# A change to a kernel

A Trainium2 kernel in raw Bass. Each change is traced through the code before it is run; then its result is given, and at the end why.

## The inputs

From the reference program:

~~~python
kernel_name = 'mk_xattn_seq_d2_seqx_r4_71c1c6'
~~~

The reference program's inputs, by name, type and shape:

~~~text
x: float32 [16, 256, 512]
ctx_2048: float32 [16, 256, 512]
mask_Bx1x2048_bf1: bool [16, 1, 512]
L0_xattn_Wq: float32 [256, 256]
L0_xattn_bq: float32 [256]
L0_xattn_Wk: float32 [256, 256]
L0_xattn_bk: float32 [256]
L0_xattn_Wv: float32 [256, 256]
L0_xattn_bv: float32 [256]
L1_xattn_Wq: float32 [32, 256]
L1_xattn_bq: float32 [32]
L1_xattn_Wk: float32 [32, 256]
L1_xattn_bk: float32 [32]
L1_xattn_Wv: float32 [256, 256]
L1_xattn_bv: float32 [256]
~~~

## The kernel

This version passes the check below. Parts that the changes do not touch are left out, as marked.

~~~python
import concourse.bass as bass
from concourse import mybir
from contextlib import ExitStack
B, C, T = 16, 256, 512
HEADS, D = 16, 16
D1 = 32
P = 128
CH = C // P
KB = T // P
HALF = HEADS // 2
# ... lines 11 to 25 stand in the diff
    ("q", 0): -69, ("q", 1): -66, ("k", 0): -57, ("k", 1): -44, ("v", 0): -14, ("shift", 0): -10, ("shift", 1): 5,
    ("k2", 0): 42, ("v2", 0): 46, ("v2", 1): 46, ("q2", 0): 55, ("s2", 0): 59, ("s2", 1): 63, ("t2", 0): 66,
    ("t2", 1): 67, ("o2", 0): 70, ("o2", 1): 74,
    "load q": -76, "load k": -75, "load maskrow 0": -47, "load maskrow 1": -29, "load v": -17, "load x": 32,
    "load ctx 1": 19, "mask": 35, "copy den": 37, "x sums 0": 40, "x sums 1": 42, "mean^2": 46, "sqrt": 50,
    "scale 0": 65, "result": 78,
    "v^2 0": -11, "v^2 1": -7, "mask x 0": 37, "mask x 1": 38, "mean 0": 43, "mean 1": 44, "var 0": 47, "var 1": 48,
    "invert": 40, "stats": 44, "ex2": 45, "clamp": 50, "x scale": 51, "x shift": 52, "x mask": 52, "scale 1": 64,
    "store q": -63, "store k": -42, "stack 0": -42, "stack 1": -28, "shift 0": -8, "shift 1": 10, "compact 0": 21,
# ... lines 35 to 56 left out
def index(d):
    return d if isinstance(d, int) else d.times(1, 0)
def exists(d):
    return not isinstance(d, int) or 0 <= d < B
def due(b, t, when):
    if t != when % STEPS:
        return None
    d = b - when // STEPS
    return d if exists(d) else None
# ... lines 66 to 71 left out
def ring_place(kind, d, n):
    if isinstance(d, int):
        return PLACE[kind, d, n]
    return JOBS.index((kind, OFFSET[kind, n], n)) % RING
def ring_before(b, kind, off, n):
    if isinstance(b, int):
        at = SEQUENCE.index((kind, b + off, n)) - RING
        return SEQUENCE[at] if at >= 0 else None
    at = JOBS.index((kind, off, n)) - RING
# ... lines 81 to 95 stand in the diff
            return ctx.enter_context(nc.sbuf_tensor(name, shape, dt))
        def sem(name):
            return ctx.enter_context(nc.semaphore(name))
        class Tally:
            def __init__(self, name, per):
                self.sem, self.per = sem(name), per
            def after(self, d, n):
                return self.sem, (max(d * self.per + n, 0) if isinstance(d, int) else d.times(self.per, n))
        turns = sem("turns")
        wq_sb, wk_sb = sb("wq_sb", [P, CH, C], fp32), sb("wk_sb", [P, CH, C], fp32)
        wv_sb, w1v_sb = sb("wv_sb", [P, CH, C], fp32), sb("w1v_sb", [P, CH, C], fp32)
        w1q_sb, w1k_sb = sb("w1q_sb", [P, CH, P], fp32), sb("w1k_sb", [P, CH, P], fp32)
        bq_sb, bk_sb = sb("bq_sb", [P, CH], fp32), sb("bk_sb", [P, CH], fp32)
        b1q_sb, b1k_sb = sb("b1q_sb", [P, 1], fp32), sb("b1k_sb", [P, 1], fp32)
        bv_sb, b1v_sb = sb("bv_sb", [P, C], fp32), sb("b1v_sb", [P, C], fp32)
# ... lines 111 to 123 stand in the diff
        mean, ex2 = sb("mean", [P, CH, T], fp32), sb("ex2", [P, CH, T], fp32)
        mask_b8, mask_b = sb("mask_b8", [P, T], mybir.dt.uint8), sb("mask_b", [P, T], fp32)
        stats, spread = sb("stats", [P, 16], fp32), sb("spread", [P, CH], fp32)
        x1 = sb("x1", [P, CH, T], fp32)
        q2, k2 = sb("q2", [P, T], fp32r), sb("k2", [P, T], fp32r)
        values2 = sb("values2", [P, KB, C], fp32)
        probs2, probs2T = sb("probs2", [P, KB, T], fp32), sb("probs2T", [P, KB, T], fp32)
# ... lines 131 to 155 stand in the diff
        result_out = Tally("result_out", 16)
        made = {k: Tally(f"made_{k}", n) for k, n in dict(
            st=STEPS, mx=STEPS, q=2, k=2, v=1, shift=2, k2=1, v2=2, q2=1, s2=2, t2=2, o2=2).items()}
# ... lines 159 to 175 stand in the diff
        stat_steps = Tally("stat_steps", 6)
        spread_done, std_done = Tally("spread_done", 1), Tally("std_done", 1)
        mean_made, ex2_made = Tally("mean_made", 2), Tally("ex2_made", 2)
        mean_squared, var_made, var_clamped = Tally("mean_squared", 1), Tally("var_made", 2), Tally("var_clamped", 1)
        x_scaled, x_shifted, x1_made = Tally("x_scaled", 2), Tally("x_shifted", 2), Tally("x1_made", 2)
        q2_hi, k2_hi = Tally("q2_hi", 1), Tally("k2_hi", 1)
        max2_done, sum2_inv, probs2_made = Tally("max2_done", 2), Tally("sum2_inv", 1), Tally("probs2_made", 2)
        def slot(kind, d, n):
            return ring[:, ring_place(kind, d, n)]
# ... lines 185 to 194 left out
        def _(sp):
            for dst, src, into in ((wq_sb, wqT, wq_in), (wk_sb, wkT, wk_in)):
                sp.dma_start(dst[:, :, :], src.rearrange("(c p) o -> p c o", p=P)).then_inc(into, 16)
            for dst, src, into in ((bq_sb, bq, wq_in), (bk_sb, bk, wk_in)):
                sp.dma_start(dst[:, :], src).then_inc(into, 16)
            sp.dma_start(mask_u8[:, :], mask_in).then_inc(mask_u8_in, 16)
            sp.wait_ge(wk_in, 32)
            for dst, src in ((wv_sb, wvT), (w1v_sb, w1vT), (w1q_sb, w1qT), (w1k_sb, w1kT)):
                sp.dma_start(dst[:, :, :], src.rearrange("(c p) o -> p c o", p=P)).then_inc(weights_in, 16)
            for dst, src in ((b1q_sb, b1q), (b1k_sb, b1k)):
# ... lines 205 to 214 stand in the diff
                sp.sem_inc(turns, 1)
                sp.wait_ge(*stack_in[half].after(d, 0))
                sp.sem_inc(turns, 1)
# ... lines 218 to 252 stand in the diff
                                     raw[g % 2][32 * i + D * m:32 * i + D * m + D, :])\
                            .then_inc(moments_in[g % 2].sem, 16)
            def pack_denominators(d):
                sp.wait_ge(*den_copied.after(d, 1))
                sp.sem_inc(turns, 1)
                sp.wait_ge(*den_out.after(d, 0))
# ... lines 259 to 265 stand in the diff
                sp.wait_ge(*inv_out.after(d, 0))
                sp.dma_start(dens[:, :], den_dram.rearrange("h (c t) -> (h c) t", t=HEADS * T // P))\
                    .then_inc(den_in.sem, 16)
            def spread_inverses(d):
# ... lines 270 to 272 left out
                sp.dma_start(inv_dram.rearrange("h (c t) -> (h c) t", t=HEADS * T // P), dens[:, :])\
# ... lines 274 to 327 left out
        def _(pe):
# ... lines 329 to 336 left out
            def project(dst, w, cols, data, start_stop=True):
                for c in range(CH):
                    last = nc.tensor.matmul(dst, w[:, c, cols], data[:, c, :], start=(c == 0), stop=(c == CH - 1))
                return last
            def project_T(dst, data, w, blocks):
                for j, kb in enumerate(blocks):
                    for c in range(CH):
                        last = nc.tensor.matmul(dst[:, j // 2, (j % 2) * C:(j % 2) * C + C],
# ... lines 345 to 347 left out
            def filler(b, kind, off, n):
                d = b + off
                ps = claim(b, kind, off, n)
                if kind == "q":
                    pe.wait_ge(*xq_in.after(d, 16))
                    last = project(ps[:, 0, :], wq_sb, slice(n * P, n * P + P), xs)
                elif kind == "k":
                    pe.wait_ge(*ctxk_in.after(d, 16))
                    last = project(ps[:, 0, :], wk_sb, slice(n * P, n * P + P), ctx_k)
                elif kind == "v":
                    pe.wait_ge(*ctxv_in.after(d, 16))
# ... lines 359 to 365 stand in the diff
                elif kind == "v2":
                    last = project_T(ps, ctx_v, w1v_sb, range(2 * n, 2 * n + 2))
                elif kind == "q2":
                    pe.wait_ge(*x1_made.after(d, 2))
                    last = project(ps[:, 0, :], w1q_sb, slice(0, P), x1)
                elif kind == "s2":
                    pe.wait_ge(*q2_made.after(d, 1))
                    pe.wait_ge(*k2_made.after(d, 1))
                    for j in range(2):
                        nb = 2 * n + j
                        last = nc.tensor.matmul(ps[:, j, :], q2[:, nb * P:nb * P + P], k2[:, :], start=True, stop=True)
                elif kind == "t2":
                    pe.wait_ge(*probs2_made.after(d, 2))
                    for j in range(2):
                        for nb in range(KB):
                            mb = 2 * n + j
                            last = nc.tensor.transpose(ps[:, j, nb * P:nb * P + P],
                                                       probs2[:, nb, mb * P:mb * P + P], ident[:, :])
                elif kind == "o2":
                    pe.wait_ge(*probs2T_made.after(d, 2))
                    pe.wait_ge(*v2_made.after(d, 2))
                    for mb in range(KB):
                        last = nc.tensor.matmul(ps[:, 0, :], values2[:, mb, n * P:n * P + P], probs2T[:, mb, :],
# ... lines 389 to 408 stand in the diff
                    pe.wait_ge(*maskrow_in[0].after(b + 2, 0))
# ... lines 410 to 435 stand in the diff
                    last = nc.tensor.matmul(den[32 * i:32 * i + 32, :], pick[:, sub // 2, :], pairs[sub % 2][:, i, :],
                                            start=(sub == 0), stop=(sub == SUBS - 1))
                last.then_inc(den_done.sem, 1)
            def body(b, p):
                if b == FIRST + 1:
# ... lines 441 to 464 stand in the diff
            iterations(pe, body)
# ... lines 466 to 480 stand in the diff
                if isinstance(d, int) and d == 0:
                    act.wait_ge(ones_made, ONES)
# ... lines 483 to 491 stand in the diff
                    d = due(b, t, when)
                    if d is not None:
                        load_maskrow(d, parity(p, when), half)
                d = due(b, t, AT["load x"])
                if d is not None:
                    if exists(d + 3):
                        act.wait_ge(*made["q"].after(d + 3, 2))
                    act.dma_start(xs[:, :, :], rows(x_in, d)).then_inc(xr_in.sem, 16)
                    act.dma_start(mask_b8[:, :], mask_in[index(d), :].partition_broadcast(P)).then_inc(mask_in_.sem, 16)
                d = due(b, t, AT["load k"])
                if d is not None and not (isinstance(d, int) and d == 0):
                    act.wait_ge(*made["k"].after(d - 1, 2))
                    act.dma_start(ctx_k[:, :, :], rows(ctx_in, d)).then_inc(ctxk_in.sem, 16)
                d = due(b, t, AT["load q"])
                if d is not None and not (isinstance(d, int) and d == 0):
                    act.wait_ge(*x_scaled.after(d - 4, 2))
                    act.dma_start(xs[:, :, :], rows(x_in, d)).then_inc(xq_in.sem, 16)
                d = due(b, t, AT["load ctx 1"])
                if d is not None:
                    if exists(d + 1):
                        act.wait_ge(*made["v"].after(d + 1, 1))
                    act.dma_start(ctx_v[:, :, :], rows(ctx_in, d)).then_inc(ctx1_in.sem, 16)
                d = due(b, t, AT["load v"])
                if d is not None:
                    if exists(d - 2):
                        act.wait_ge(*made["k2"].after(d - 2, 1))
                        act.wait_ge(*made["v2"].after(d - 2, 2))
                    act.dma_start(ctx_v[:, :, :], rows(ctx_in, d)).then_inc(ctxv_in.sem, 16)
                d = due(b, t, AT["result"])
                if d is not None:
                    act.wait_ge(*result_made.after(d, 2))
                    act.dma_start(rows(out, d), x1[:, :, :]).then_inc(result_out.sem, 16)
            def exp2(d, n):
# ... lines 525 to 527 left out
                for nb in (2 * n, 2 * n + 1):
                    nc.scalar.activation(probs2[:, nb, :], slot("s2", d, n)[:, nb % 2, :], ACT.Exp,
                                         bias=stats2[:, 0, nb:nb + 1], accum_out=stats2[:, 1, nb:nb + 1])\
# ... lines 531 to 537 left out
            def copy_moments(d, g):
                act.wait_ge(*att_done.after(d, 2 * g + 2))
                act.wait_ge(*moments_in[g % 2].after(d, 16 * 2 * GROUP * (g // 2)))
                nc.scalar.activation(raw[g % 2][:, :], att[:, :], ACT.Copy).then_inc(att_copied.sem, 1)
            def part_1(n, kind, d, half, bias):
                act.wait_ge(*made[kind].after(d, half + 1))
                if half == 0:
                    if n == 0:
                        act.wait_ge(*parts_out[1].after(d, 0))
                    else:
# ... lines 548 to 556 stand in the diff
            act.wait_ge(wk_in, 32)
            def body(b, p):
                for t in range(STEPS):
                    if exists(b):
                        exp(b, t)
                    loads(b, p, t)
                    for g in range(HEADS // GROUP):
                        d = due(b, t, 8 * g + 10)
                        if d is not None:
                            copy_moments(d, g)
                    d = due(b, t, AT["copy den"])
                    if d is not None:
# ... lines 569 to 579 stand in the diff
                        for nb in range(2):
                            last = nc.scalar.activation(probs2[:, nb, :], probs2[:, nb, :], ACT.Copy,
                                                        scale=stats2[:, 2, nb:nb + 1])
                        last.then_inc(probs2_made.sem, 1)
                    d = due(b, t, AT["mask"])
                    if d is not None:
                        act.wait_ge(*mask_in_.after(d, 16))
                        nc.scalar.activation(mask_b[:, :], mask_b8[:, :], ACT.Copy, accum_out=stats[:, 0:1])\
# ... lines 588 to 610 left out
                    for kind, off, n in FILLERS[t]:
# ... lines 612 to 621 left out
                        elif kind == "k2":
                            act.wait_ge(*made["k2"].after(b + off, 1))
# ... lines 624 to 626 left out
                        elif kind == "q2":
                            act.wait_ge(*made["q2"].after(b + off, 1))
                            act.wait_ge(*made["s2"].after(b + off - 1, 2))
                            nc.scalar.activation(q2[:, :], slot("q2", b + off, 0)[:, 0, :], ACT.Identity, bias=b1q_sb[:, :])\
                                .then_inc(q2_hi.sem, 1)
            iterations(act, body)
            act.wait_ge(*result_out.after(B, 0))
        @block.gpsimd
        def _(pool):
            nc.gpsimd.memset(ident[:, :], 0.0).then_inc(consts, 1)
            pool.wait_ge(consts, 1)
# ... lines 638 to 665 stand in the diff
                        if d is not None:
                            pool.wait_ge(*v_biased.after(d, 1))
                            cols = slice(HEADS * 2 * half, HEADS * 2 * half + HEADS * 2)
                            v = values[parity(p, when)][:, :, :, :].rearrange("p k h e -> p (k h) e")
                            nc.gpsimd.tensor_tensor(out=v[:, cols, D:2 * D], in0=v[:, cols, 0:D], in1=v[:, cols, 0:D],
                                                    op=ALU.mult).then_inc(v_squared.sem, 1)
                        d = due(b, t, AT[f"mask x {half}"])
                        if d is not None:
                            pool.wait_ge(*mask_ready.after(d, 1))
                            pool.wait_ge(*xr_in.after(d, 16))
                            nc.gpsimd.tensor_tensor(out=xs[:, half, :], in0=xs[:, half, :], in1=mask_b[:, :],
                                                    op=ALU.mult).then_inc(x_masked.sem, 1)
                        d = due(b, t, AT[f"mean {half}"])
                        if d is not None:
                            pool.wait_ge(*moments_in[0].after(d + 1, 0))
                            pool.wait_ge(*moments_in[1].after(d + 1, 0))
                            pool.wait_ge(*inv_in.after(d, 16 * CH))
                            nc.gpsimd.tensor_tensor(out=mean[:, half, :], in0=mean[:, half, :], in1=inv_den[:, half, :],
                                                    op=ALU.mult).then_inc(mean_made.sem, 1)
                        d = due(b, t, AT[f"var {half}"])
                        if d is not None:
                            pool.wait_ge(*mean_squared.after(d, 1))
                            pool.wait_ge(*ex2_made.after(d, 2))
                            nc.gpsimd.tensor_tensor(out=ex2[:, half, :], in0=ex2[:, half, :], in1=square[:, half, :],
                                                    op=ALU.subtract).then_inc(var_made.sem, 1)
                    d = due(b, t, AT["x mask"])
                    if d is not None:
# ... lines 693 to 699 stand in the diff
            nc.vector.memset(pick[:, :, :], 0.0).then_inc(pick_cleared, 1)
            dve.wait_ge(pick_cleared, 1)
            for g in range(SUBS // 2):
# ... lines 703 to 728 stand in the diff
                ps = slot("v", d, 0)
                for kb in range(KB):
                    last = nc.vector.tensor_tensor(
                        out=dst[:, kb, :, 0:D],
                        in0=ps[:, kb // 2, (kb % 2) * C:(kb % 2) * C + C].rearrange("p (h d) -> p h d", d=D),
                        in1=bv_sb[:, :].rearrange("p (h d) -> p h d", d=D), op=ALU.add)
                last.then_inc(v_biased.sem, 1)
            def add_value2_bias(d, n):
                dve.wait_ge(*made["v2"].after(d, n + 1))
                if n == 0:
                    dve.wait_ge(*made["o2"].after(d - 1, 2))
                nc.vector.tensor_tensor(out=values2[:, 2 * n:2 * n + 2, :],
                                        in0=slot("v2", d, n)[:, 0, :].rearrange("p (k c) -> p k c", k=2),
                                        in1=b1v_sb[:, :].unsqueeze(1).to_broadcast([P, 2, C]),
                                        op=ALU.add).then_inc(v2_made.sem, 1)
            def shift_rows(d, half):
                ps = slot("shift", d, half)[0:32, 0, 0:P]
                dve.wait_ge(*made["shift"].after(d, half + 1))
# ... lines 747 to 759 stand in the diff
                nc.vector.reciprocal(s[:, 1:2], s[:, 0:1]).then_inc(stat_steps.sem, 1)
                dve.wait_ge(*stat_steps.after(d, 1))
                dve.wait_ge(*x_sum.after(d, 2))
                nc.vector.tensor_scalar(s[:, 6:8], s[:, 2:4], s[:, 1:2], None, ALU.mult).then_inc(stat_steps.sem, 1)
                dve.wait_ge(*x_sumsq.after(d, 2))
                dve.wait_ge(*stat_steps.after(d, 2))
                nc.vector.tensor_tensor(out=s[:, 8:10], in0=s[:, 6:8], in1=s[:, 6:8], op=ALU.mult)\
                    .then_inc(stat_steps.sem, 1)
                dve.wait_ge(*stat_steps.after(d, 3))
                nc.vector.scalar_tensor_tensor(out=s[:, 10:12], in0=s[:, 4:6], scalar=s[:, 1:2], in1=s[:, 8:10],
                                               op0=ALU.mult, op1=ALU.subtract).then_inc(stat_steps.sem, 1)
# ... lines 771 to 773 left out
            def split_q2(d):
                ps = slot("q2", d, 0)[:, 0, :]
# ... lines 776 to 779 left out
            def split_k2(d):
                ps = slot("k2", d, 0)[:, 0, :]
                dve.wait_ge(*k2_hi.after(d, 1))
                for lo in (32, 96):
                    last = nc.vector.scalar_tensor_tensor(
                        out=k2[lo:lo + 32, :], in0=ps[lo:lo + 32], scalar=b1k_sb[lo:lo + 32, :],
                        in1=k2[lo:lo + 32, :].bitcast(fp32), op0=ALU.add, op1=ALU.subtract)
                last.then_inc(k2_made.sem, 1)
            def body(b, p):
                for t in range(STEPS):
                    if exists(b + 1):
# ... lines 791 to 797 stand in the diff
                        if d is not None:
                            dve.wait_ge(*made["s2"].after(d, n + 1))
                            nc.vector.reduce_max(stats2[:, 0, 2 * n:2 * n + 2], slot("s2", d, n), axis=AX.X,
                                                 negate=True).then_inc(max2_done.sem, 1)
# ... lines 802 to 806 left out
                    if d is not None:
                        dve.wait_ge(*moments_in[0].after(d + 1, 0))
                        dve.wait_ge(*moments_in[1].after(d + 1, 0))
                        dve.wait_ge(*inv_in.after(d, 16 * CH))
                        for half in range(CH):
                            nc.vector.tensor_tensor(out=ex2[:, half, :], in0=ex2[:, half, :], in1=inv_den[:, half, :],
                                                    op=ALU.mult).then_inc(ex2_made.sem, 1)
# ... lines 814 to 822 left out
                    if d is not None:
# ... lines 824 to 827 left out
                        for half in range(CH):
                            nc.vector.scalar_tensor_tensor(out=x1[:, half, :], in0=xs[:, half, :],
                                                           scalar=stats[:, 6 + half:7 + half], in1=ex2[:, half, :],
                                                           op0=ALU.subtract, op1=ALU.mult).then_inc(x_scaled.sem, 1)
                    d = due(b, t, AT["x shift"])
                    if d is not None:
                        dve.wait_ge(*stat_steps.after(d, 6))
                        for half in range(CH):
                            dve.wait_ge(*x_scaled.after(d, half + 1))
                            nc.vector.scalar_tensor_tensor(out=x1[:, half, :], in0=x1[:, half, :],
                                                           scalar=stats[:, 12 + half:13 + half], in1=mean[:, half, :],
                                                           op0=ALU.mult, op1=ALU.add).then_inc(x_shifted.sem, 1)
                    d = due(b, t, AT["x mask"])
                    if d is not None:
                        dve.wait_ge(*x_shifted.after(d, 2))
                        nc.vector.tensor_tensor(out=x1[:, 1, :], in0=x1[:, 1, :], in1=mask_b[:, :],
                                                op=ALU.mult).then_inc(x1_made.sem, 1)
                    d = due(b, t, AT["scale 1"])
                    if d is not None:
                        dve.wait_ge(*exp2_done.after(d, KB))
                        nc.vector.reciprocal(stats2[:, 2, :], stats2[:, 1, :]).then_inc(sum2_inv.sem, 1)
                        dve.wait_ge(*sum2_inv.after(d, 1))
                        for nb in range(2, KB):
                            last = nc.vector.tensor_scalar(probs2[:, nb, :], probs2[:, nb, :], stats2[:, 2, nb:nb + 1],
                                                           None, ALU.mult)
                        last.then_inc(probs2_made.sem, 1)
                    for kind, off, n in FILLERS[t]:
# ... lines 855 to 861 left out
                        elif kind == "v":
                            dve.wait_ge(*att_done.after(d - 2, SUBS))
# ... lines 864 to 872 left out
                        elif kind == "o2":
                            dve.wait_ge(*made["o2"].after(d, n + 1))
                            nc.vector.tensor_tensor(out=x1[:, n, :], in0=slot("o2", d, n)[:, 0, :], in1=x1[:, n, :],
                                                    op=ALU.add).then_inc(result_made.sem, 1)
# ... lines 877 to 902 left out
~~~

## The check

Each version is built for the chip and then run in the instruction-level simulator with its race detector on. The run must end, and the outputs must be finite and agree with the reference within bounds. A version can fail by a data race, a semaphore race, a deadlock, NaN or inf, wrong values, a read of memory that it has not written, or a refusal by the build. The simulator fills memory that was never written with NaN and refuses most reads of bytes that still belong to an earlier tile. The race detector takes semaphore waits and drains, with what follows from them, as order. Queue order serves between TensorE's matmuls and transposes, except in the row-tile case below; on another engine it does not order a compute instruction's write after an earlier compute instruction's read, whatever the distance. It also counts as data races, when nothing orders them, two engines on one PSUM bank and 32-partition quadrant, reads included; two matmuls from different row tiles of one tiling mode into one bank and quadrant; and two Pool instructions in which different Q7 cores both read or both write the same 16 partitions, the cores being counted from each operand's start partition. A wait on an engine's compute instruction covers its earlier compute instructions. Most reads of SBUF or PSUM bytes last written under another tensor's name are refused, padding included.

## Change 1, to the kernel above

~~~diff
--- before.py
+++ after.py
@@ -11,15 +11,16 @@
 STEPS = 2 * HEADS
 GROUP = 4
 SUBS = STEPS // GROUP
-PARTS = 3
-Q_PARTS = (0, 1, 0, 1, 0, 2)
-K_PARTS = (0, 0, 1, 1, 2, 0)
+PARTS = 2
+Q_PARTS = (0, 1, 0)
+K_PARTS = (0, 0, 1)
+STRIP = 64
 ROW_MASK = D * len(Q_PARTS)
 ROW_MAX = ROW_MASK + 1
 ROWS = ROW_MAX + PARTS
+PAIRS = GROUP // 2
 SCALE = 1.0 / float(D) ** 0.5
 MASKED = 3.0e38
-TWO_BF16_ONES = 1.0 + 0x3F80 * 2.0 ** -23
 EPS = 1e-5
 RING = 3
 AT = {
@@ -81,15 +82,15 @@
     k, o, m = JOBS[at]
     return k, (b + o if at >= 0 else b - 1 + o), m
 def build(nc, x_in, ctx_in, mask_in, wqT, bq, wkT, bk, wvT, bv, w1qT, b1q, w1kT, b1k, w1vT, b1v, out):
-    fp32, bf16, fp32r = mybir.dt.float32, mybir.dt.bfloat16, mybir.dt.float32r
+    fp32, fp32r = mybir.dt.float32, mybir.dt.float32r
     ALU, ACT, AX = mybir.AluOpType, mybir.ActivationFunctionType, mybir.AxisListType
-    parts_dram = [[nc.dram_tensor(f"parts_{n}{p}", (PARTS, C, T), bf16, kind="Internal").ap()
+    parts_dram = [[nc.dram_tensor(f"parts_{n}{p}", (PARTS, C, T), fp32, kind="Internal").ap()
                    for p in range(2)] for n in "qk"]
-    shift_dram = [[nc.dram_tensor(f"shift_{h}{p}", (PARTS, HALF * KB, P), bf16, kind="Internal").ap()
+    shift_dram = [[nc.dram_tensor(f"shift_{h}{p}", (PARTS, HALF * KB, P), fp32, kind="Internal").ap()
                    for p in range(2)] for h in range(2)]
     den_dram = nc.dram_tensor("den_dram", (HEADS, T), fp32, kind="Internal").ap()
     inv_dram = nc.dram_tensor("inv_dram", (HEADS, T), fp32, kind="Internal").ap()
-    maskrow_dram = nc.dram_tensor("maskrow", (B, HEADS * T), bf16, kind="Internal").ap()
+    maskrow_dram = nc.dram_tensor("maskrow", (B, T), fp32, kind="Internal").ap()
     ctx = ExitStack()
     with ctx:
         def sb(name, shape, dt):
@@ -111,13 +112,13 @@
         ident, pick = sb("ident", [P, P], fp32), sb("pick", [P, SUBS // 2, 32], fp32)
         xs, ctx_k = sb("xs", [P, CH, T], fp32), sb("ctx_k", [P, CH, T], fp32)
         ctx_v = sb("ctx_v", [P, CH, T], fp32)
-        split, rest = sb("split", [P, CH, PARTS, T], bf16), sb("rest", [P, T], fp32)
-        q_stack = [sb(f"q_stack{p}", [P, HEADS, T], bf16) for p in range(2)]
-        k_stack = [sb(f"k_stack{p}", [P, HEADS, T], bf16) for p in range(2)]
-        row_max = sb("row_max", [P, 2, HALF * KB], fp32)
-        neg_max, neg_rest = sb("neg_max", [32, PARTS, P], bf16), sb("neg_rest", [32, P], fp32)
+        split = sb("split", [P, CH, PARTS, T], fp32r)
+        q_stack = [sb(f"q_stack{p}", [P, HALF, T], fp32r) for p in range(2)]
+        k_stack = [sb(f"k_stack{p}", [P, HALF, T], fp32r) for p in range(2)]
+        row_max = sb("row_max", [P, 2, 2, HALF // 2 * KB], fp32)
+        neg_max = sb("neg_max", [32, PARTS, P], fp32r)
         values = [sb(f"values{p}", [P, KB, HEADS, 2 * D], fp32) for p in range(2)]
-        probs = [sb(f"probs{p}", [P, GROUP, 2, T], fp32) for p in range(2)]
+        probs = [sb(f"probs{p}", [P, 2, GROUP, T], fp32) for p in range(2)]
         pairs = [sb(f"pairs{p}", [P, GROUP, T], fp32) for p in range(2)]
         raw = [sb(f"raw{p}", [P, T], fp32) for p in range(2)]
         den_rows, dens = sb("den_rows", [P, T], fp32), sb("dens", [P, HEADS * T // P], fp32)
@@ -131,25 +132,25 @@
         stats2 = sb("stats2", [P, 3, KB], fp32)
         mask_u8 = raw[0][0:B, 0:T // 4].bitcast(mybir.dt.uint8)
         mask_f = probs[1][0:B, 0, 0, :]
-        maskrow = probs[0][0:B, :, :, :].rearrange("p a b t -> p (a b t)").bitcast(bf16)[:, 0:HEADS * T]
         inv_den, square = probs2[:, 0:CH, :], probs2[:, CH:2 * CH, :]
         ring = ctx.enter_context(nc.psum_tensor("ring", [P, RING, 2, T], fp32))
         att = ctx.enter_context(nc.psum_tensor("att", [P, T], fp32))
         den = ctx.enter_context(nc.psum_tensor("den", [P, T], fp32))
         pick_cleared = sem("pick_cleared")
-        ONES = SUBS // 2 + len(k_stack)
+        ONES = SUBS // 2 + 2 * len(k_stack)
+        CONSTS = 2 + 2 * len(q_stack)
         wq_in, wk_in, mask_u8_in = sem("wq_in"), sem("wk_in"), sem("mask_u8_in")
         WEIGHTS = 16 * 8
         weights_in, consts, ones_made, mask_scaled = sem("weights_in"), sem("consts"), sem("ones_made"), sem("mask_scaled")
-        maskrow_made, maskrow_out = sem("maskrow_made"), sem("maskrow_out")
+        maskrow_out = sem("maskrow_out")
         xq_in, xr_in = Tally("xq_in", 16), Tally("xr_in", 16)
         ctxk_in, ctxv_in, ctx1_in = Tally("ctxk_in", 16), Tally("ctxv_in", 16), Tally("ctx1_in", 16)
         mask_in_ = Tally("mask_in_", 16)
         parts_out = [Tally(f"parts_out_{n}", 32) for n in "qk"]
-        stack_in = [Tally(f"stack_in{h}", 16 * 2 * len(Q_PARTS)) for h in range(2)]
-        maskrow_in = [Tally(f"maskrow_in{h}", 16) for h in range(2)]
+        stack_in = [Tally(f"stack_in{h}", 16 * 4 * len(Q_PARTS)) for h in range(2)]
+        maskrow_in = [Tally(f"maskrow_in{h}", 32) for h in range(2)]
         shift_out = [Tally(f"shift_out{h}", 16) for h in range(2)]
-        shift_in = [Tally(f"shift_in{h}", 16) for h in range(2)]
+        shift_in = [Tally(f"shift_in{h}", 32) for h in range(2)]
         moments_in = [Tally(f"moments_in{n}", 16 * HEADS) for n in range(2)]
         den_out, den_in = Tally("den_out", 16 * GROUP), Tally("den_in", 16)
         inv_out, inv_in = Tally("inv_out", 16), Tally("inv_in", 16 * CH)
@@ -159,17 +160,15 @@
         att_done, den_done = Tally("att_done", SUBS), Tally("den_done", SUBS)
         exp_done, max_done = Tally("exp_done", STEPS), Tally("max_done", STEPS)
         rest_made = [Tally(f"rest_made_{n}", 2) for n in "qk"]
-        v_biased, shift_rest = Tally("v_biased", 1), Tally("shift_rest", 2)
+        v_biased = Tally("v_biased", 1)
         k2_made, v2_made, q2_made = Tally("k2_made", 1), Tally("v2_made", 2), Tally("q2_made", 1)
         exp2_done, probs2T_made, result_made = Tally("exp2_done", KB), Tally("probs2T_made", 2), Tally("result_made", 2)
+        part1 = [Tally(f"part1_{n}", 2) for n in "qk"]
+        neg1, neg2 = Tally("neg1", 2), Tally("neg2", 2)
         FREED = dict(st=(exp_done, 1), mx=(max_done, 1), q=(rest_made[0], 1), k=(rest_made[1], 1),
-                     v=(v_biased, 1), shift=(shift_rest, 1), k2=(k2_made, 1), v2=(v2_made, 1),
+                     v=(v_biased, 1), shift=(neg2, 1), k2=(k2_made, 1), v2=(v2_made, 1),
                      q2=(q2_made, 1), s2=(exp2_done, 2), t2=(probs2T_made, 1), o2=(result_made, 1))
-        part1 = [Tally(f"part1_{n}", 2) for n in "qk"]
-        part2 = [Tally(f"part2_{n}", 2) for n in "qk"]
-        part3 = [Tally(f"part3_{n}", 2) for n in "qk"]
-        neg1, neg2, neg3 = Tally("neg1", 2), Tally("neg2", 2), Tally("neg3", 2)
-        v_squared, pair_done = Tally("v_squared", 2), Tally("pair_done", STEPS)
+        v_squared, pair_done = Tally("v_squared", 2), Tally("pair_done", SUBS * PAIRS)
         att_copied, den_copied, inv_made = Tally("att_copied", 4), Tally("den_copied", 1), Tally("inv_made", 1)
         mask_ready, x_masked = Tally("mask_ready", 1), Tally("x_masked", 2)
         x_sum, x_sumsq = Tally("x_sum", 2), Tally("x_sumsq", 2)
@@ -205,10 +204,10 @@
                 sp.dma_start(dst[:, :], src).then_inc(weights_in, 16)
             for dst, src in ((bv_sb, bv), (b1v_sb, b1v)):
                 sp.dma_start(dst[:, :], src.partition_broadcast(P)).then_inc(weights_in, 16)
-            sp.wait_ge(consts, 4)
+            sp.wait_ge(consts, CONSTS)
             sp.wait_ge(ones_made, ONES)
-            sp.wait_ge(maskrow_made, HEADS)
-            sp.dma_start(maskrow_dram, maskrow).then_inc(maskrow_out, 16)
+            sp.wait_ge(mask_scaled, 1)
+            sp.dma_start(maskrow_dram, mask_f).then_inc(maskrow_out, 16)
             sp.wait_ge(maskrow_out, 16)
             def load_stack(d, p, half):
                 sp.wait_ge(*made["st"].after(d - 2, 16 * half + 16))
@@ -218,35 +217,38 @@
                 sp.wait_ge(*parts_out[0].after(d, 32))
                 sp.sem_inc(turns, 1)
                 sp.wait_ge(*parts_out[1].after(d, 32))
-                here = slice(half * HALF, half * HALF + HALF)
+                here = slice(half * HALF // 2, half * HALF // 2 + HALF // 2)
                 for n, (stack, order) in enumerate(((q_stack[p], Q_PARTS), (k_stack[p], K_PARTS))):
-                    for j, part in enumerate(order):
-                        src = parts_dram[n][p][part, half * P:half * P + P, :]
-                        sp.dma_start(stack[D * j:D * j + D, here, :], src.rearrange("(h d) t -> d h t", d=D))\
-                            .then_inc(stack_in[half].sem, 16)
+                    for a in range(2):
+                        for j, part in enumerate(order):
+                            row, ch = STRIP * a + D * j, P * a + P // 2 * half
+                            src = parts_dram[n][p][part, ch:ch + P // 2, :]
+                            sp.dma_start(stack[row:row + D, here, :].bitcast(fp32),
+                                         src.rearrange("(h d) t -> d h t", d=D)).then_inc(stack_in[half].sem, 16)
             def load_shift(d, p, half):
-                sp.wait_ge(*neg3.after(d, half + 1))
+                sp.wait_ge(*neg2.after(d, half + 1))
                 sp.sem_inc(turns, 1)
                 sp.wait_ge(*shift_out[half].after(d, 0))
-                sp.dma_start(shift_dram[half][p].rearrange("s r i -> r s i"), neg_max[:, :, :])\
+                sp.dma_start(shift_dram[half][p].rearrange("s r i -> r s i"), neg_max[:, :, :].bitcast(fp32))\
                     .then_inc(shift_out[half].sem, 16)
                 sp.wait_ge(*shift_out[half].after(d, 16))
                 sp.sem_inc(turns, 1)
                 sp.wait_ge(*shift_in[half].after(d, 0))
-                sp.dma_start(q_stack[p][ROW_MAX:ROWS, half * HALF:(half + 1) * HALF, :],
-                             shift_dram[half][p].rearrange("s (h q) i -> s h (q i)", q=KB))\
-                    .then_inc(shift_in[half].sem, 16)
+                for a in range(2):
+                    src = shift_dram[half][p][:, 16 * a:16 * a + 16, :]
+                    sp.dma_start(q_stack[p][STRIP * a + ROW_MAX:STRIP * a + ROWS, 4 * half:4 * half + 4, :].bitcast(fp32),
+                                 src.rearrange("s (h q) i -> s h (q i)", q=KB)).then_inc(shift_in[half].sem, 16)
             def store_parts(n, d, p):
                 for half in range(2):
-                    sp.wait_ge(*part3[n].after(d, half + 1))
+                    sp.wait_ge(*rest_made[n].after(d, half + 1))
                     sp.dma_start(parts_dram[n][p][:, half * P:half * P + P, :].rearrange("s p t -> p s t"),
-                                 split[:, half, :, :]).then_inc(parts_out[n].sem, 16)
+                                 split[:, half, :, :].bitcast(fp32)).then_inc(parts_out[n].sem, 16)
             def compact(d, g):
                 sp.wait_ge(*att_copied.after(d, g + 1))
                 sp.sem_inc(turns, 1)
                 sp.wait_ge(*x_shifted.after(d, 0))
                 for i in range(GROUP):
-                    head = GROUP * g + i
+                    head = HALF * (i % 2) + PAIRS * g + i // 2
                     row = D * (head % HALF)
                     for m, dst in enumerate((mean, ex2)):
                         sp.dma_start(dst[row:row + D, head // HALF, :],
@@ -259,7 +261,7 @@
                 sp.sem_inc(turns, 1)
                 sp.wait_ge(*den_in.after(d, 0))
                 for i in range(GROUP):
-                    sp.dma_start(den_dram.rearrange("(g i) t -> i g t", i=GROUP)[i],
+                    sp.dma_start(den_dram.rearrange("(a g c) t -> c a g t", a=2, c=2)[i // 2, i % 2],
                                  den_rows[32 * i:32 * i + HEADS // GROUP, :]).then_inc(den_out.sem, 16)
                 sp.wait_ge(*den_out.after(d, 16 * GROUP))
                 sp.sem_inc(turns, 1)
@@ -359,7 +361,7 @@
                     last = project_T(ps, ctx_v, wv_sb, range(KB))
                 elif kind == "shift":
                     pe.wait_ge(*max_done.after(d, 16 * n + 16))
-                    last = nc.tensor.transpose(ps[0:32, 0, 0:P], row_max[:, n, :], ident[:, :])
+                    last = nc.tensor.transpose(ps[0:32, 0, 0:P], row_max[:, n, :, :].rearrange("p a r -> p (a r)"), ident[:, :])
                 elif kind == "k2":
                     pe.wait_ge(*ctx1_in.after(d, 16))
                     last = project(ps[:, 0, :], w1k_sb, slice(0, P), ctx_v)
@@ -389,20 +391,19 @@
                                                 start=(mb == 0), stop=(mb == KB - 1))
                 last.then_inc(made[kind].sem, 1)
             def scores(b, p, t):
-                sub, i = divmod(t, GROUP)
-                head, kp = GROUP * (sub // 2) + i, sub % 2
+                g, kb, pair = t // 8, t // 2 % 4, t % 2
                 ps = claim(b, "st", 0, t)
                 if t == 0:
-                    pe.wait_ge(*shift_in[0].after(b, 16))
+                    pe.wait_ge(*shift_in[0].after(b, 32))
                 if t == 16:
-                    pe.wait_ge(*shift_in[1].after(b, 16))
-                for j in range(2):
-                    kb = 2 * kp + j
-                    last = nc.tensor.matmul(ps[:, j, :], k_stack[p][0:ROWS, head, kb * P:kb * P + P],
-                                            q_stack[p][0:ROWS, head, :], start=True, stop=True)
+                    pe.wait_ge(*shift_in[1].after(b, 32))
+                for a in range(2):
+                    rows = slice(STRIP * a, STRIP * a + ROWS)
+                    last = nc.tensor.matmul(ps[:, a, :], k_stack[p][rows, PAIRS * g + pair, kb * P:kb * P + P],
+                                            q_stack[p][rows, PAIRS * g + pair, :], start=True, stop=True)
                 last.then_inc(made["st"].sem, 1)
             def maxima(b, o, t):
-                head, qp = divmod(t, 2)
+                h, qb = divmod(t, KB)
                 ps = claim(b, "mx", 1, t)
                 if t == 0:
                     pe.wait_ge(*stack_in[0].after(b + 2, 0))
@@ -410,26 +411,26 @@
                 if t == 16:
                     pe.wait_ge(*stack_in[1].after(b + 2, 0))
                     pe.wait_ge(*maskrow_in[1].after(b + 2, 0))
-                for j in range(2):
-                    qb = 2 * qp + j
-                    last = nc.tensor.matmul(ps[:, j, :], q_stack[o][0:ROW_MAX, head, qb * P:qb * P + P],
-                                            k_stack[o][0:ROW_MAX, head, :], start=True, stop=True)
+                for a in range(2):
+                    rows = slice(STRIP * a, STRIP * a + ROW_MAX)
+                    last = nc.tensor.matmul(ps[:, a, :], q_stack[o][rows, h, qb * P:qb * P + P],
+                                            k_stack[o][rows, h, :], start=True, stop=True)
                 last.then_inc(made["mx"].sem, 1)
-            def attend(d, p, sub, kb):
-                g = sub // 2
-                if kb % 2 == 0:
-                    pe.wait_ge(*exp_done.after(d, GROUP * sub + GROUP))
+            def attend(d, p, sub, odd):
+                g, kb = sub // 2, 2 * (sub % 2) + odd
+                pe.wait_ge(*exp_done.after(d, GROUP * sub + 2 * odd + 2))
                 if kb == 0:
                     pe.wait_ge(*att_copied.after(d, g))
                     if g == 0:
                         pe.wait_ge(*v_squared.after(d, 2))
                 for i in range(GROUP):
-                    last = nc.tensor.matmul(att[32 * i:32 * i + 32, :], values[p][:, kb, GROUP * g + i, :],
-                                            probs[sub % 2][:, i, kb % 2, :], start=(kb == 0), stop=(kb == KB - 1))
-                if kb % 2 == 1:
+                    head = HALF * (i % 2) + PAIRS * g + i // 2
+                    last = nc.tensor.matmul(att[32 * i:32 * i + 32, :], values[p][:, kb, head, :],
+                                            probs[sub % 2][:, odd, i, :], start=(kb == 0), stop=(kb == KB - 1))
+                if odd:
                     last.then_inc(att_done.sem, 1)
             def denominators(d, sub):
-                pe.wait_ge(*pair_done.after(d, GROUP * sub + GROUP))
+                pe.wait_ge(*pair_done.after(d, PAIRS * sub + PAIRS))
                 if sub == 0:
                     pe.wait_ge(*den_copied.after(d, 0))
                 for i in range(GROUP):
@@ -441,24 +442,24 @@
                     pe.wait_ge(wk_in, 32)
                 if b == FIRST + 2:
                     pe.wait_ge(weights_in, WEIGHTS)
-                    pe.wait_ge(consts, 4)
+                    pe.wait_ge(consts, CONSTS)
                     pe.wait_ge(ones_made, ONES)
                 for t in range(STEPS):
-                    sub, quad = t // GROUP - 1, t % GROUP
+                    sub, quad = divmod(t, GROUP)
                     if exists(b):
                         scores(b, p, t)
                     if exists(b + 1):
                         maxima(b, 1 - p, t)
-                    if quad < 2:
-                        if sub < 0 and exists(b - 1):
-                            attend(b - 1, 1 - p, SUBS - 1, 2 + quad)
-                        if sub >= 0 and exists(b):
-                            attend(b, p, sub, 2 * (sub % 2) + quad)
-                    if quad == 3:
-                        if sub < 0 and exists(b - 1):
-                            denominators(b - 1, SUBS - 1)
-                        if sub >= 0 and exists(b):
-                            denominators(b, sub)
+                    if quad == 1 and sub == 0 and exists(b - 1):
+                        attend(b - 1, 1 - p, SUBS - 1, 1)
+                    if quad == 1 and sub > 0 and exists(b):
+                        attend(b, p, sub - 1, 1)
+                    if quad == 2 and sub == 0 and exists(b - 1):
+                        denominators(b - 1, SUBS - 1)
+                    if quad == 2 and sub > 0 and exists(b):
+                        denominators(b, sub - 1)
+                    if quad == 3 and exists(b):
+                        attend(b, p, sub, 0)
                     for kind, off, n in FILLERS[t]:
                         if exists(b + off):
                             filler(b, kind, off, n)
@@ -466,15 +467,15 @@
         @block.scalar
         def _(act):
             def exp(b, t):
-                sub, i = divmod(t, GROUP)
-                if i == 0:
+                sub, odd, pair = t // GROUP, t // 2 % 2, t % 2
+                if t % GROUP == 0:
                     if b == 0 and t == 0:
                         act.wait_ge(maskrow_out, 16)
                     act.wait_ge(*att_done.after(b, sub - 1))
-                    act.wait_ge(*pair_done.after(b, GROUP * (sub - 1)))
+                    act.wait_ge(*pair_done.after(b, PAIRS * (sub - 1)))
                 act.wait_ge(*made["st"].after(b, t + 1))
-                nc.scalar.activation(probs[sub % 2][:, i, :, :], slot("st", b, t), ACT.Exp, scale=SCALE)\
-                    .then_inc(exp_done.sem, 1)
+                nc.scalar.activation(probs[sub % 2][:, odd, 2 * pair:2 * pair + 2, :], slot("st", b, t), ACT.Exp,
+                                     scale=SCALE).then_inc(exp_done.sem, 1)
             def rows(dram, d):
                 return dram[index(d)].rearrange("(c p) t -> p c t", p=P)
             def load_maskrow(d, p, half):
@@ -483,9 +484,10 @@
                     act.wait_ge(maskrow_out, 16)
                 act.wait_ge(*made["st"].after(d - 2, 16 * half + 16))
                 act.wait_ge(*maskrow_in[half].after(d, 0))
-                act.dma_start(k_stack[p][ROW_MASK:ROW_MASK + 1, half * HALF:(half + 1) * HALF, :],
-                              maskrow_dram[bass.ds(index(d), 1), half * HALF * T:(half + 1) * HALF * T]
-                              .rearrange("o (h t) -> o h t", t=T)).then_inc(maskrow_in[half].sem, 16)
+                for row in (ROW_MASK, STRIP + ROW_MASK):
+                    act.dma_start(k_stack[p][row:row + 1, 4 * half:4 * half + 4, :].bitcast(fp32),
+                                  maskrow_dram[bass.ds(index(d), 1), :].unsqueeze(1).to_broadcast([1, HALF // 2, T]))\
+                        .then_inc(maskrow_in[half].sem, 16)
             def loads(b, p, t):
                 for half in range(2):
                     when = AT[f"load maskrow {half}"]
@@ -548,9 +550,6 @@
                         act.wait_ge(*parts_out[0].after(d, 32))
                 nc.scalar.activation(split[:, half, 0, :], slot(kind, d, half)[:, 0, :], ACT.Identity,
                                      bias=bias[:, half:half + 1]).then_inc(part1[n].sem, 1)
-            def part_2(n, d, half):
-                act.wait_ge(*rest_made[n].after(d, half + 1))
-                nc.scalar.activation(split[:, half, 1, :], rest[:, :], ACT.Copy).then_inc(part2[n].sem, 1)
             act.dma_start(xs[:, :, :], rows(x_in, 0)).then_inc(xq_in.sem, 16)
             act.dma_start(ctx_k[:, :, :], rows(ctx_in, 0)).then_inc(ctxk_in.sem, 16)
             act.wait_ge(wq_in, 32)
@@ -569,11 +568,6 @@
                         act.wait_ge(*den_done.after(d, SUBS))
                         act.wait_ge(*den_out.after(d, 0))
                         nc.scalar.activation(den_rows[:, :], den[:, :], ACT.Copy).then_inc(den_copied.sem, 1)
-                    for n, kind in enumerate("qk"):
-                        for half in range(2):
-                            d = due(b, t, AT[kind, half] + 1)
-                            if d is not None:
-                                part_2(n, d, half)
                     d = due(b, t, AT["scale 0"])
                     if d is not None:
                         act.wait_ge(*sum2_inv.after(d, 1))
@@ -638,28 +632,21 @@
             nc.gpsimd.affine_select(out=ident[:, :], in_=ident[:, :], compare_op=ALU.not_equal, fill=1.0, base=0,
                                     pattern=[[-1, P]], channel_multiplier=1).then_inc(consts, 1)
             for n, stack in enumerate(q_stack):
-                pool.wait_ge(consts, 2 + n)
-                nc.gpsimd.memset(stack[ROW_MASK:P, :, :].bitcast(fp32), TWO_BF16_ONES).then_inc(consts, 1)
-            def part_3(n, d, half):
-                pool.wait_ge(*part2[n].after(d, half + 1))
-                nc.gpsimd.tensor_tensor(out=split[:, half, 2, :], in0=rest[:, :], in1=split[:, half, 1, :],
-                                        op=ALU.subtract).then_inc(part3[n].sem, 1)
-            def pair(b, t):
-                sub, i = divmod(t, GROUP)
-                if i == 0:
+                for a, row in enumerate((32, STRIP + 32)):
+                    pool.wait_ge(consts, 2 + 2 * n + a)
+                    nc.gpsimd.memset(stack[row:row + 32, :, :].bitcast(fp32), 1.0).then_inc(consts, 1)
+            def add_pair(b, t):
+                sub, pair = t // GROUP, t % 2
+                if pair == 0:
                     pool.wait_ge(*den_done.after(b, sub - 1))
                 pool.wait_ge(*exp_done.after(b, t + 1))
-                nc.gpsimd.tensor_tensor(out=pairs[sub % 2][:, i, :], in0=probs[sub % 2][:, i, 0, :],
-                                        in1=probs[sub % 2][:, i, 1, :], op=ALU.add).then_inc(pair_done.sem, 1)
+                here = slice(2 * pair, 2 * pair + 2)
+                nc.gpsimd.tensor_tensor(out=pairs[sub % 2][:, here, :], in0=probs[sub % 2][:, 0, here, :],
+                                        in1=probs[sub % 2][:, 1, here, :], op=ALU.add).then_inc(pair_done.sem, 1)
             def body(b, p):
                 for t in range(STEPS):
-                    if exists(b):
-                        pair(b, t)
-                    for n, kind in enumerate("qk"):
-                        for half in range(2):
-                            d = due(b, t, AT[kind, half] + 2)
-                            if d is not None:
-                                part_3(n, d, half)
+                    if t % GROUP >= 2 and exists(b):
+                        add_pair(b, t)
                     for half in range(2):
                         when = AT[f"v^2 {half}"]
                         d = due(b, t, when)
@@ -693,7 +680,7 @@
                         pool.wait_ge(*x_shifted.after(d, 1))
                         nc.gpsimd.tensor_tensor(out=x1[:, 0, :], in0=x1[:, 0, :], in1=mask_b[:, :],
                                                 op=ALU.mult).then_inc(x1_made.sem, 1)
-            pool.wait_ge(consts, 4)
+            pool.wait_ge(consts, CONSTS)
             iterations(pool, body)
         @block.vector
         def _(dve):
@@ -703,26 +690,18 @@
                 nc.vector.memset(pick[:, g, :].rearrange("p (k j) -> p j k", j=SUBS // 2)[:, g, :], 1.0)\
                     .then_inc(ones_made, 1)
             for stack in k_stack:
-                nc.vector.memset(stack[ROW_MASK:P, :, :].bitcast(fp32), TWO_BF16_ONES).then_inc(ones_made, 1)
+                for row in (32, STRIP + 32):
+                    nc.vector.memset(stack[row:row + 32, :, :].bitcast(fp32), 1.0).then_inc(ones_made, 1)
             dve.wait_ge(mask_u8_in, 16)
             nc.vector.tensor_scalar(mask_f, mask_u8[:, :], 1.0, MASKED, ALU.subtract, ALU.mult)\
                 .then_inc(mask_scaled, 1)
-            dve.wait_ge(mask_scaled, 1)
-            for h in range(HEADS):
-                nc.vector.tensor_copy(maskrow[:, h * T:h * T + T], mask_f).then_inc(maskrow_made, 1)
             dve.wait_ge(wq_in, 32)
             dve.wait_ge(wk_in, 32)
             dve.wait_ge(weights_in, WEIGHTS)
             def part_rest(n, kind, d, half, bias):
                 dve.wait_ge(*part1[n].after(d, half + 1))
-                if half == 1:
-                    dve.wait_ge(*part3[n].after(d, 1))
-                elif n == 0:
-                    dve.wait_ge(*part3[1].after(d, 0))
-                else:
-                    dve.wait_ge(*part3[0].after(d, 2))
-                nc.vector.scalar_tensor_tensor(out=rest[:, :], in0=slot(kind, d, half)[:, 0, :],
-                                               scalar=bias[:, half:half + 1], in1=split[:, half, 0, :],
+                nc.vector.scalar_tensor_tensor(out=split[:, half, 1, :], in0=slot(kind, d, half)[:, 0, :],
+                                               scalar=bias[:, half:half + 1], in1=split[:, half, 0, :].bitcast(fp32),
                                                op0=ALU.add, op1=ALU.subtract).then_inc(rest_made[n].sem, 1)
             def add_value_bias(d, dst):
                 dve.wait_ge(*made["v"].after(d, 1))
@@ -747,13 +726,8 @@
                 dve.wait_ge(*shift_out[1 - half].after(d + half - 1, 16))
                 nc.vector.tensor_scalar(neg_max[:, 0, :], ps, -1.0, None, ALU.mult).then_inc(neg1.sem, 1)
                 dve.wait_ge(*neg1.after(d, half + 1))
-                nc.vector.scalar_tensor_tensor(out=neg_rest[:, :], in0=ps, scalar=-1.0, in1=neg_max[:, 0, :],
-                                               op0=ALU.mult, op1=ALU.subtract).then_inc(shift_rest.sem, 1)
-                dve.wait_ge(*shift_rest.after(d, half + 1))
-                nc.vector.tensor_copy(neg_max[:, 1, :], neg_rest[:, :]).then_inc(neg2.sem, 1)
-                dve.wait_ge(*neg2.after(d, half + 1))
-                nc.vector.tensor_tensor(out=neg_max[:, 2, :], in0=neg_rest[:, :], in1=neg_max[:, 1, :],
-                                        op=ALU.subtract).then_inc(neg3.sem, 1)
+                nc.vector.scalar_tensor_tensor(out=neg_max[:, 1, :], in0=ps, scalar=-1.0, in1=neg_max[:, 0, :].bitcast(fp32),
+                                               op0=ALU.mult, op1=ALU.subtract).then_inc(neg2.sem, 1)
             def instance_stats(d):
                 s = stats
                 dve.wait_ge(*mask_ready.after(d, 1))
@@ -791,7 +765,7 @@
                         dve.wait_ge(*made["mx"].after(b + 1, t + 1))
                         if t % 16 == 0:
                             dve.wait_ge(*made["shift"].after(b, t // 16 + 1))
-                        nc.vector.reduce_max(row_max[:, t // 16, 2 * (t % 16):2 * (t % 16) + 2], slot("mx", b + 1, t),
+                        nc.vector.reduce_max(row_max[:, t // 16, :, t % 16], slot("mx", b + 1, t),
                                              axis=AX.X).then_inc(max_done.sem, 1)
                     for n in range(2):
                         d = due(b, t, AT["s2", n])
~~~

### Trace

1. Hunks in order.
- Constants: `PARTS = 2`, `STRIP = 64`, three-entry part orders, so `ROW_MASK = 48`, `ROW_MAX = 49`, `ROWS = 51`, `PAIRS = 2`.
- DRAM: parts, shift and maskrow become fp32; maskrow is `(B, T)`.
- SBUF: `split`, stacks and `neg_max` are fp32r; `rest` and `neg_rest` go; `row_max` and `probs` are re-laid.
- Semaphores: `ONES`, `CONSTS`, `stack_in`, `maskrow_in` and `shift_in` are recounted; part2, part3, neg3 and shift_rest go; `FREED["shift"]` becomes neg2; `pair_done` counts 16.
- SP: `load_stack`, `load_shift`, `store_parts`, `compact` and the `den_dram` view.
- PE: two 64-row strips in `scores` and `maxima`; new `attend` and `denominators` schedule.
- ACT: `exp` layout, two maskrow DMAs, `part_2` gone.
- Pool: strip memsets, `add_pair` every other pair of steps.
- DVE: strip memsets, `part_rest`, `shift_rows`, `reduce_max` output.

2. Space. `split` goes from 2·3·512·2 = 6144 to 2·2·512·4 = 8192 bytes; `rest` frees 2048. Each stack stays 16384 bytes. `neg_max` goes from 768 to 1024 bytes and `neg_rest` frees 512. `row_max` stays 256. The net is 256 bytes less. PSUM is unchanged: 6 ring banks plus `att` and `den`.

3. Start-up counts. Pool: memset→1, select→2, then four strip memsets waiting 2, 3, 4, 5, ending at 6 = `CONSTS`. Their start partitions are 32 and 96, so Q7 cores counted from the start differ from those of `ident` at partition 0. Can two unordered Pool writes meet? Each `pool.wait_ge(consts, 2 + 2 * n + a)` waits for its predecessor, and `pool.wait_ge(consts, CONSTS)` stands before the body, so no. DVE: 4 pick memsets and 4 strip memsets give 8 = `ONES`. SP waits for both before `load_stack`, and ACT waits `ones_made` before the first maskrow row.

4. Who writes every row the matmuls read? Strip a, j = 0, 1, 2 fills rows 64a+0..47. Row 64a+48 is 1.0 in `q_stack` (memset 32:64 and 96:128) and the mask in `k_stack`. Rows 64a+49..50 are 1.0 in `k_stack` and the shift in `q_stack`. `maxima` reads 49 rows, `scores` reads 51. Nothing unwritten is read.

5. Stack channels. `ch = 128a + 64·half`, 64 channels, four heads into slots 4·half..4·half+3, so slot h in strip a is head 8a+h. DMAs per half: 2·2·3 = 12, times 16 = 192, the tally. Half 0 now needs both channel halves; SP waits `parts_out[..].after(d, 32)`, both stores. Scores t=0..15 use slots 2·(t//8)+t%2 = 0..3, and maxima t//4 = 0..3, matching the wait `made["st"].after(d - 2, 16 * half + 16)`.

6. Does a store into `parts_dram[n][p]` for d overtake the read by the half 1 load of d-2, which now also touches channels 64..127? The store waits `rest_made`, behind PE's projection q at offset -69. PE ran maxima t=16 for d-2 at offset -96+16 = -80, and that step waited `stack_in[1]` through d-2. The order follows.

7. `split` without part3. Can DVE's write of `split[:, half, 1, :]` race an earlier store's read? DVE waits `part1`; ACT's half 0 part waited `parts_out[1].after(d, 0)` for q or `parts_out[0].after(d, 32)` for k, which covers both stores. Half 1 follows the same ACT wait. `store_parts` waits `rest_made`, which implies part1. The ring slot is freed by the later reader. All closed.

8. Shift. `reduce_max` writes `[P, 2]` at `row_max[:, t // 16, :, t % 16]`. The transpose gives row 16a + 4(h%4) + qb. `shift_dram[..][:, 16a:16a+16]` splits into h=4, q=4, landing in slots 4·half.. of strip a. Two DMAs give 32, as PE waits. neg2 is the last reader of the PSUM slot, waits neg1, and is the freeing event. `neg_max` reuse waits the other half's `shift_out`.

9. Row tiles. Strip 0 writes `ps[:, 0, :]`, strip 64 writes `ps[:, 1, :]`: separate 2 KiB banks. Both `st` and `mx` keep this mapping, so an even bank sees only row tile 0 and an odd bank only row tile 64 in this mode. Other jobs reach a slot through `claim`, whose tallies follow the readers. The increment sits on the strip 64 matmul; does it cover strip 0? The Trainium skill's TensorE page states that matmuls complete in program order even when tiled, and the check lets a wait cover earlier instructions. Start partitions 0 and 64 with 51 rows are legal row tile starts.

10. Probability layout. t=0: kb 0, pair 0 → `probs[0][:, 0, 0:2]`; t=3: kb 1, pair 1 → `[:, 1, 2:4]`; t=13: g=1, kb=2, pair=1, sub=3, odd=0; t=31: g=3, kb=3, pair=1, sub=7, odd=1. Index i = 2·pair + a, so head 8(i%2)+2g+i//2, used alike in `attend` and `compact`. `den_dram` view `[i // 2, i % 2]` selects c=i//2, a=i%2, head 8a+2g+c. It agrees.

11. Waits in the schedule. `attend(sub, 0)` runs at t=4sub+3 with exp count 4sub+2; `attend(sub-1, 1)` at t=4sub+1 with count 4sub. The att bank restarts at 8g+3 and needs `att_copied` g, made by ACT at 8(g-1)+10 = 8g+2. That copy needs `att_done` 2g, issued by PE at 8g+1. For g=0 the same holds across the iteration: t=1, t=2, t=3. No cycle. `exp` for sub reuses probs of sub-2 and waits `att_done` sub-1 and `pair_done` 2(sub-1): both cover subs through sub-2.

12. Pairs. Pool at t=4sub+2 and +3 adds odd 0 and odd 1 for pair 0 and 1, after `exp_done` t+1. Count 2 per sub, 16 per instance. `denominators(sub-1)` at 4sub+2 waits 2sub. For d=0, sub 0 runs at t=6 and needs the earlier `den_copied` made at t=5, whose `den_done` came at t=2. No cycle; pair buffers wait `den_done` sub-1.

13. Mask path. `mask_scaled` 1, then the DMA of `mask_f` `[16, 512]`. `exp` waits `maskrow_out` before touching probs. Source `[1, 4, 512]` by step 0 is a broadcast source, which the DMA page allows. Two DMAs give 32.

14. Dtypes and values. DMAs bitcast both sides to fp32, so no cast on a hardware queue arises. Parts hi·hi, lo·hi and hi·lo are kept, dropping only lo·lo, which is likely precise enough. The mask and ones arrive in fp32r operands through fp32 views; 1.0 is exact and -3e38 stays finite under rounding. Whether the builder objects to such producers, the Trainium skill does not say; no printed line shows a refusal.

15. Weighing. No fault was found. The riskiest new access is the pair of row-tiled matmuls in one ring slot, closed by `ps[:, a, :]` giving each strip its own bank. Remaining doubt lies in fp32r producer rules and left-out lines. The forecast is a pass.

Verdict before the run: it passes the check (chance of passing: 77 in 100).

### Result

The version passed the check. It also gave the right result on a Trainium2 chip.

## Why change 1 passed

A near version failed with a data race:

~~~text
RaceCondition: Serialization hazard (Pool instruction with Q7 core 2 writing SBUF partitions 32-47 then Pool instruction with Q7 core 0 writing SBUF partitions 32-47): the earlier instruction is Pool instruction #7 and engine Pool is only synchronized with Pool instructions through #5 when the current instruction issues; two Q7 cores both reading, or both writing, the same 16 SBUF partitions at the same time can corrupt data and hang the Pool engine (seen on trn2 hardware). Make the Pool engine wait for the earlier instruction's completion before it issues the current one.
Earlier instruction:
[cut]
~~~

From that version to this one:

~~~diff
--- before.py
+++ after.py
@@ -83,5 +83,5 @@
     return k, (b + o if at >= 0 else b - 1 + o), m
 def build(nc, x_in, ctx_in, mask_in, wqT, bq, wkT, bk, wvT, bv, w1qT, b1q, w1kT, b1k, w1vT, b1v, out):
-    fp32, bf16, fp32r = mybir.dt.float32, mybir.dt.bfloat16, mybir.dt.float32r
+    fp32, fp32r = mybir.dt.float32, mybir.dt.float32r
     ALU, ACT, AX = mybir.AluOpType, mybir.ActivationFunctionType, mybir.AxisListType
     parts_dram = [[nc.dram_tensor(f"parts_{n}{p}", (PARTS, C, T), fp32, kind="Internal").ap()
@@ -632,6 +632,7 @@
             nc.gpsimd.affine_select(out=ident[:, :], in_=ident[:, :], compare_op=ALU.not_equal, fill=1.0, base=0,
                                     pattern=[[-1, P]], channel_multiplier=1).then_inc(consts, 1)
-            for stack in q_stack:
-                for row in (32, STRIP + 32):
+            for n, stack in enumerate(q_stack):
+                for a, row in enumerate((32, STRIP + 32)):
+                    pool.wait_ge(consts, 2 + 2 * n + a)
                     nc.gpsimd.memset(stack[row:row + 32, :, :].bitcast(fp32), 1.0).then_inc(consts, 1)
             def add_pair(b, t):
~~~

The easiest place to break is the Pool set-up. The settled map counts Q7 cores from the operand's start partition. The memset and `affine_select` on `ident` start at partition 0, so core 2 serves partitions 32-47. The strip memset `stack[row:row + 32, :, :]` with row 32 has core 0 there. The message states the rule: two cores writing the same 16 partitions at once are a hazard, even when the tensors differ.

The near version had the same memsets with no wait before them. Its message names core 2 then core 0 on 32-47, with Pool synchronized only through #5 when the earlier instruction is #7. That is likely the `affine_select` followed by the first strip memset; the cut message does not print the pair.

In this version `pool.wait_ge(consts, 2 + 2 * n + a)` is 2 at n=0, a=0, and `consts` reaches 2 only when the select completes. That one wait also covers the start-96 memsets, where the select has core 6 and the memset core 0. The later waits for 3, 4 and 5 separate memsets that put the same cores on the same partitions, or touch disjoint ones. The kernel before the change had `pool.wait_ge(consts, 2 + n)` in this place.

The trace in hindsight. The forecast was right. Step 3 decided it: it named the differing Q7 cores and closed them with the chain of waits 2, 3, 4, 5.

Step 12 is false in "For d=0, sub 0 runs at t=6 and needs the earlier den_copied": `den_copied.after(d, 0)` is 0 at d=0, so nothing is needed; the t=5 copy and t=2 count hold from d=1.

Step 14 is false in "DMAs bitcast both sides to fp32": only the SBUF side carries `.bitcast(fp32)`; the DRAM tensors are declared fp32.

Step 9 rested on `claim`, which is left out, and step 14 guessed at precision and at what the builder accepts. The result settles that the build takes these fp32r writes and matmuls and that two parts are precise enough for the check.

To carry over. When Pool memsets are moved to new start partitions, recount the Q7 cores from each operand's start and look for a completion wait after any earlier Pool write in which other cores serve the same 16 partitions, whichever tensor it writes.
